# A change to a kernel

A Trainium2 kernel in raw Bass. Each change is traced through the code before it is run; then its result is given, and at the end why.

## The inputs

From the reference program:

~~~python
kernel_name = 'mk_sandwich_d1_jaxref_r4_f4a655'
~~~

The reference program's inputs, by name, type and shape:

~~~text
L0_attn_x: float32 [4, 1024, 256]
L0_attn_norm_w: float32 [256]
L0_attn_in_proj_w: float32 [256, 1024]
L0_attn_conv_w: float32 [512, 1, 4]
L0_attn_dt_w: float32 [512, 512]
L0_attn_dt_b: float32 [512]
L0_attn_A_log: float32 [512, 16]
L0_attn_B_w: float32 [512, 16]
L0_attn_C_w: float32 [512, 16]
L0_attn_D_skip: float32 [512]
L0_attn_out_proj_w: float32 [512, 256]
L0_ffn_gate_w: float32 [256, 8]
L0_ffn_Wg: float32 [8, 256, 704]
L0_ffn_Wu: float32 [8, 256, 704]
L0_ffn_Wd: float32 [8, 704, 256]
L0_ffn_Sg: float32 [256, 352]
L0_ffn_Su: float32 [256, 352]
L0_ffn_Sd: float32 [352, 256]
~~~

## The kernel

This version passes the check below. Parts that the changes do not touch are left out, as marked.

~~~python
from contextlib import ExitStack
import concourse.bass as bass
from concourse import mybir
F32 = mybir.dt.float32
I32 = mybir.dt.int32
U32 = mybir.dt.uint32
ALU = mybir.AluOpType
ACT = mybir.ActivationFunctionType
AX = mybir.AxisListType
P = 128
DM = 256
DI = 512
NS = 16
TAPS = 4
E = 8
TOPK = 2
FI = 704
SI = 352
NTOK = 4096
CH = 512
NCH = NTOK // CH
J = CH // P
KD = DM // P
ND = DI // P
# ... lines 25 to 30 stand in the diff
FIT = [(t * P, min(P, FI - t * P)) for t in range((FI + P - 1) // P)]
NSI = len(SIT)
# ... lines 33 to 46 left out
    for loop in range(-2, NCH + 2):
# ... lines 48 to 52 left out
def build(nc, x, norm_w, in_proj_w, conv_w, dt_w, dt_b, A_log, B_w, C_w, D_skip, out_proj_w,
          gate_w, Wg, Wu, Wd, Sg, Su, Sd, out):
# ... lines 55 to 64 stand in the diff
        def sbp(name, shape, dt=F32):
# ... lines 66 to 84 stand in the diff
        def bank(name):
            return ctx.enter_context(nc.psum_tensor(name, [P, 512], F32))
# ... lines 87 to 89 left out
        w_out = sb("w_out", [P, ND, DM])
# ... lines 91 to 107 left out
        st = sb("st", [P, J, 6])
        mv = sb("mv", [P, J, 2])
        va = sb("va", [P, J])
        r0 = sb("r0", [P, J])
        tn = sb("tn", [P, J])
# ... lines 113 to 123 left out
        bb = sb("bb", [P, NB, CH])
        hh = sb("hh", [P, 2, ND, CH])
        hl = sb("hl", [P, NS, ND])
        hs = sb("hs", [P, 2, CH])
        yT = [sb(f"yT{i}", [P, J, DI]) for i in range(2)]
        xr = sb("xr", [P, J, DM])
        st2 = sb("st2", [P, J, 6])
        mv2 = sb("mv2", [P, J, 2])
        va2 = sb("va2", [P, J])
        r2 = sb("r2", [P, J])
# ... lines 134 to 140 stand in the diff
        ix = sb("ix", [P, J, E], U32)
        ixf = sb("ixf", [P, J, TOPK])
        oh = sb("oh", [P, TOPK, J, E])
        mm_ = sb("mm_", [P, J + 1, E])
# ... lines 145 to 151 stand in the diff
        posl = sb("posl", [P, J, TOPK], U32)
        sgs = sb("sgs", [P, NSI, CH])
        sh = on
        cnt = sb("cnt", [P, E])
        cnti = sb("cnti", [P, E], I32)
        nti = sb("nti", [P, E], I32)
# ... lines 158 to 175 stand in the diff
        A = [bank(f"A{i}") for i in range(NQ)]
        full = [sem(f"full{i}") for i in range(NQ)]
        free = [sem(f"free{i}") for i in range(NQ)]
        s_w = sem("s_w"); s_w2 = sem("s_w2"); s_c = sem("s_c"); s_id = sem("s_id"); s_cst = sem("s_cst"); s_an = sem("s_an")
        s_x = sem("s_x"); s_p0v = sem("s_p0v"); s_p0r = sem("s_p0r"); s_p0n = sem("s_p0n"); s_xn = sem("s_xn")
        s_ln = sem("s_ln"); s_sil = sem("s_sil"); s_ssil = sem("s_ssil"); s_dt = sem("s_dt"); s_u = sem("s_u")
        s_bb = sem("s_bb"); s_bs = sem("s_bs"); s_bl = [sem(f"s_bl{i}") for i in range(NR)]; s_a = sem("s_a"); s_scan = sem("s_scan")
        s_ht = sem("s_ht"); s_y = sem("s_y"); s_hl = sem("s_hl")
        s_xr = sem("s_xr"); s_o1 = sem("s_o1"); s_o2 = sem("s_o2"); s_o3 = sem("s_o3"); s_x1 = sem("s_x1")
        s_l1 = sem("s_l1"); s_l2 = sem("s_l2"); s_l3 = sem("s_l3"); s_xf = sem("s_xf"); s_x1s = sem("s_x1s")
        s_hd = sem("s_hd"); s_ex = sem("s_ex"); s_ln0 = sem("s_ln0"); s_ln1 = sem("s_ln1"); s_ln2 = sem("s_ln2")
# ... lines 187 to 193 stand in the diff
            return full[PLACE[name, c][0]]
        def freesem(name, c):
# ... lines 196 to 206 left out
        def summed(e, m):
            if m % J:
                e.wait_ge(s_y, (J - 1) * (m // J) + m % J)
            else:
# ... lines 211 to 229 stand in the diff
                    e.wait_ge(s_xn, J * c)
                e.dma_start(xp[:], rows_of(x_rows, c)).then_inc(s_x, 16)
        def sp_proj(e, k, c):
            if k == 37:
                emptied(e, "bT", c)
                e.dma_start(b_d[c * NS:(c + 1) * NS, :], bT[0:NS, :]).then_inc(s_bs, 16)
        def sp_post(e, k, c):
            if k == 1:
                e.dma_start(xr[:], rows_of(x_rows, c)).then_inc(s_xr, 16)
            if k == 35:
                e.wait_ge(s_x1, c + 1)
                e.dma_start(rows_of(x1_d, c), xr[:]).then_inc(s_x1s, 16)
            if k == SLOTS - 1:
                e.wait_ge(s_xf, J * (c + 1))
                e.wait_ge(s_x1s, 16 * (c + 1))
        def sp_row(e, c, n):
# ... lines 246 to 250 left out
            e.dma_start(br[:, n % NR, :], b_d[c * NS + n:c * NS + n + 1, :].broadcast_to([P, CH])).then_inc(s_bl[n % NR], 16)
        def sp_main(e, c, k):
            if k % ND == 0:
                n = k // ND + AHEAD_ROW // ND
                if n < NS:
# ... lines 256 to 261 stand in the diff
            e.dma_start(w_gt[:], gate_w.rearrange("(k p) n -> p k n", p=P)).then_inc(s_w2, 16)
            e.dma_start(w_sg[:], Sg.rearrange("(k p) n -> p k n", p=P)).then_inc(s_w2, 16)
            e.dma_start(w_su[:], Su.rearrange("(k p) n -> p k n", p=P)).then_inc(s_w2, 16)
            for t, (i0, n) in enumerate(SIT):
                e.dma_start(w_sd[0:n, t, :], Sd[i0:i0 + n, :]).then_inc(s_w2, 16)
# ... lines 267 to 488 left out
        def act_post(e, k, c):
# ... lines 490 to 495 left out
            if k == 25:
                e.wait_ge(s_o1, c + 1)
                e.activation(r2[:], va2[:], ACT.Ln).then_inc(s_ln1, 1)
                e.wait_ge(s_ln1, c + 1)
                e.activation(r2[:], r2[:], ACT.Exp, scale=-0.5).then_inc(s_o2, 1)
            if k == 32:
                e.wait_ge(s_o3, c + 1)
                for j in range(J):
                    i = e.activation(on[:, j, :], on[:, j, :], ACT.Identity, scale=r2[:, j:j + 1], bias=nmr2[:, j:j + 1])
                i.then_inc(s_on, 1)
            if k == 39:
                e.wait_ge(s_l1, c + 1)
                e.activation(r2[:], va2[:], ACT.Ln).then_inc(s_ln2, 1)
                e.wait_ge(s_ln2, c + 1)
                e.activation(r2[:], r2[:], ACT.Exp, scale=-0.5).then_inc(s_l2, 1)
            if k == 45:
                if c:
# ... lines 513 to 519 stand in the diff
                    e.copy(xfT[:, h, :], at(f"xfT{h}", c)[:]).then_inc(freesem(f"xfT{h}", c), 1)
            if k == 58:
                e.wait_ge(s_m, c + 1)
                e.activation(e2[:], dif[:], ACT.Exp).then_inc(s_e2, 1)
# ... lines 524 to 590 left out
        def dve_post(e, k, c):
# ... lines 592 to 635 left out
            if k == 56:
                e.wait_ge(s_cr, 4 * c + 3)
                for kk in range(TOPK):
                    i = e.tensor_tensor(oh[:, kk, :, :], iota_e[:].unsqueeze(1).broadcast_to([P, J, E]),
                                        ixf[:, :, kk:kk + 1].broadcast_to([P, J, E]), ALU.is_equal)
                i.then_inc(s_cr, 1)
            if k == 59:
                filled(e, "rank", c)
                e.tensor_tensor(pos8[:], at("rank", c)[:, 0:J * E].rearrange("p (j e) -> p j e", e=E),
                                base[:].unsqueeze(1).broadcast_to([P, J, E]), ALU.add).then_inc(s_cp, 1)
            if k == 60:
                e.wait_ge(s_cp, 3 * c + 1)
                e.tensor_tensor(base[:], base[:], at("rank", c)[:, J * E:(J + 1) * E], ALU.add).then_inc(freesem("rank", c), 1)
            if k == 62:
# ... lines 650 to 656 stand in the diff
            for t, (i0, n) in enumerate(SIT):
                if k == (60, 61, SLOTS + 1)[t]:
                    e.wait_ge(s_ssil, NSI * c + t + 1)
                    filled(e, f"su{t}", c)
                    e.tensor_tensor(sgs[0:n, t, :], sgs[0:n, t, :], at(f"su{t}", c)[0:n, :], ALU.mult).then_inc(freesem(f"su{t}", c), 1)
        def dve_scan(e, c, k):
# ... lines 663 to 673 left out
            e.tensor_tensor_scan(hh[:, n % 2, d, :], bA[g % NA][:], bb[:, k % NB, :], hl[:, n, d:d + 1] if c % 2 else 0.0,
                                 ALU.mult, ALU.add).then_inc(s_scan, 1)
        def dve_sum(e, c, k):
# ... lines 677 to 683 left out
            if n == 1:
                if d == 1:
                    emptied(e, "bc", c)
                e.tensor_scalar(yy[:, d, :], bH[g % NH][:], cm, None, ALU.mult).then_inc(s_y, 1)
            else:
                summed(e, g - 2 * ND)
                e.scalar_tensor_tensor(out=yy[:, d, :], in0=bH[g % NH][:], scalar=cm, in1=yy[:, d, :],
                                       op0=ALU.mult, op1=ALU.add).then_inc(s_y, 1)
        def table_ends(e):
# ... lines 693 to 695 left out
            e.tensor_copy(tif[:], tii[:]).then_inc(s_te, 1)
            e.wait_ge(s_te, 1)
            e.tensor_scalar(padf[:], base[:], iopf[:, 0:1], None, ALU.add)
            e.tensor_tensor(cnt[:], base[:], capf[:], ALU.subtract).then_inc(s_te, 1)
            e.wait_ge(s_te, 2)
            e.tensor_copy(padi[:], padf[:]).then_inc(s_pad, 1)
            e.tensor_scalar(cnti[:], cnt[:], float(P - 1), None, ALU.add).then_inc(s_te, 1)
            e.wait_ge(s_te, 3)
            e.tensor_single_scalar(nti[:], cnti[:], P.bit_length() - 1, ALU.arith_shift_right).then_inc(s_te, 1)
            e.wait_ge(s_te, 4)
# ... lines 706 to 734 stand in the diff
                if c:
                    e.wait_ge(s_xn, J * c)
                e.tensor_scalar(va[:], mv[:, :, 1], 1.0 + EPS_RMS, EPS_LN * EPS_RMS, ALU.mult, ALU.add).then_inc(s_p0v, 1)
            if k == 54:
                newton(e, s_p0r, s_nx, s_p0n, c, mv, va, r0, tn, nmr)
        def pool_proj(e, k, c):
            par = c % 2
            if k == 5:
                if c:
                    filled(e, "cv3", c - 1)
                if c % 2:
                    e.tensor_copy(xin[:, :, 0:TAPS - 1], xin[:, :, CH:CH + TAPS - 1]).then_inc(s_hd, 1)
                else:
                    e.memset(xin[:, :, 0:TAPS - 1], 0.0).then_inc(s_hd, 1)
            for m in range(ND):
                if k == (43, 47, 51, 56)[m]:
                    e.wait_ge(s_ln, ND * c + m + 1)
                    e.tensor_tensor(dt[par][:, m, :], dt[par][:, m, :], u[par][:, m, :], ALU.add).then_inc(s_dt, 1)
                if k == (44, 48, 52, 57)[m]:
                    e.wait_ge(s_dt, ND * c + m + 1)
                    emptied(e, f"cv{m}", c)
                    e.tensor_tensor(u[par][:, m, :], dt[par][:, m, :], xc[par][:, m, :], ALU.mult).then_inc(s_u, 1)
        def pool_post(e, k, c):
            if k == 24:
                e.wait_ge(s_co, 3 * c + 3)
                if c:
                    e.wait_ge(s_xf, J * c)
                e.tensor_scalar(va2[:], mv2[:, :, 1], 1.0, EPS_LN, ALU.mult, ALU.add).then_inc(s_o1, 1)
            if k == 28:
                newton(e, s_o2, s_no, s_o3, c, mv2, va2, r2, tn2, nmr2)
            if k == 37:
                e.wait_ge(s_cl, 2 * c + 2)
                e.tensor_scalar(va2[:], mv2[:, :, 1], 1.0, EPS_LN, ALU.mult, ALU.add).then_inc(s_l1, 1)
            if k == 41:
                newton(e, s_l2, s_nl, s_l3, c, mv2, va2, r2, tn2, nmr2)
            if k == 55:
# ... lines 771 to 776 stand in the diff
            if k == 61:
                e.wait_ge(s_e2, c + 1)
                e.tensor_scalar(e2p[:], e2[:], 1.0, None, ALU.add)
                e.wait_ge(s_cp, 3 * c + 1)
                for kk in range(TOPK):
                    i = e.tensor_tensor(prd[:, kk, :, :], oh[:, kk, :, :], pos8[:], ALU.mult)
                i.then_inc(s_cp, 1)
            if k == SLOTS:
                e.wait_ge(s_cp, 3 * c + 3)
# ... lines 786 to 795 stand in the diff
                e.tensor_tensor(xr[:].rearrange("p j d -> p (j d)"), xr[:].rearrange("p j d -> p (j d)"),
                                on[:].rearrange("p j d -> p (j d)"), ALU.add).then_inc(s_x1, 1)
            for j in range(J):
# ... lines 799 to 804 stand in the diff
        def pool_input(e, c, k):
# ... lines 806 to 813 left out
            e.tensor_tensor(bb[:, k % NB, :], u[c % 2][:, d, :], br[:, n % NR, :], ALU.mult).then_inc(s_bb, 1)
# ... lines 815 to 821 left out
        def pool_last(e, c, n):
            e.wait_ge(s_scan, c * SLOTS + n * ND + ND)
            e.tensor_copy(hl[:, n, :], hh[:, n % 2, :, CH - 1]).then_inc(s_hl, 1)
        block = ctx.enter_context(nc.Block())
        @block.sync
        def _(e):
# ... lines 828 to 834 left out
            e.dma_start(dskip[:], D_skip.rearrange("(k p) -> p k", p=P), allow_slow_non_contiguous=True).then_inc(s_w, 16)
# ... lines 836 to 841 stand in the diff
                for k in range(SLOTS):
# ... lines 843 to 848 left out
                    if loop + 2 < NCH:
# ... lines 850 to 855 stand in the diff
            e.memset(below[:], 1.0).then_inc(s_c, 1)
            e.memset(ones[:], 1.0).then_inc(s_c, 1)
# ... lines 858 to 871 stand in the diff
                    for k in range(AHEAD_POOL):
# ... lines 873 to 886 left out
            e.wait_ge(s_pad, 1)
            for x_ in range(E):
                e.indirect_dma_start(out=xs_d, out_offset=bass.IndirectOffsetOnAxis(ap=padi[:, x_:x_ + 1], axis=0),
                                     in_=zro[:], in_offset=None).then_inc(s_padd, 16)
# ... lines 891 to 893 left out
        def _(e):
# ... lines 895 to 900 left out
            for loop in range(-2, NCH + 2):
# ... lines 902 to 904 left out
                for k in range(SLOTS):
# ... lines 906 to 916 left out
                    if loop + 2 < NCH:
# ... lines 918 to 924 stand in the diff
                    if 0 <= loop < NCH or loop == NCH and k < ND:
# ... lines 926 to 935 left out
                    if loop + 2 < NCH:
# ... lines 937 to 950 stand in the diff
            i.then_inc(s_cst, 1)
            e.wait_ge(s_cst, 4)
            for loop in range(-2, NCH + 2):
                for k in range(SLOTS):
# ... lines 955 to 966 left out
                    if loop == NCH + 1 and k == 4:
# ... lines 968 to 974 stand in the diff
        def bank(name):
# ... lines 976 to 1017 stand in the diff
            for f in range(2):
                for k in range(KD):
                    i = e.matmul(banks[f][:, 0:FH], xtT[:, t % 2, k, :], w[:, bass.ds(ex * (KD * FI) + (k * FI + f * FH), FH)],
# ... lines 1021 to 1033 left out
        def pe_turn_h(e, t):
# ... lines 1035 to 1038 left out
            for q, (i0, n) in enumerate(FIT):
                b, o = (bHA, q) if q < NB4 else (bHB, q - NB4)
# ... lines 1041 to 1051 stand in the diff
            e.wait_ge(s_kb, t + 1)
            if t:
                e.wait_ge(s_yt, t)
            else:
                e.wait_ge(s_zr, 2)
            for q in range(NF):
# ... lines 1058 to 1145 stand in the diff
            n = NF - 1
            for x_ in range(E):
                o = x_ * KD * FI
                e.dma_start(w_g[:, o:o + KD * FI].rearrange("p (k n) -> p k n", k=KD), Wg[x_].rearrange("(k p) n -> p k n", p=P)).then_inc(s_wt, 16)
                e.dma_start(w_u[:, o:o + KD * FI].rearrange("p (k n) -> p k n", k=KD), Wu[x_].rearrange("(k p) n -> p k n", p=P)).then_inc(s_wt, 16)
                o = x_ * NF * DM
# ... lines 1152 to 1183 stand in the diff
            ex = None
            for t in range(NT + 1):
                last = ex
                if t < NT:
# ... lines 1188 to 1202 left out
        def _(e):
            for t in range(-1, NT + 1):
# ... lines 1205 to 1211 left out
                if t >= 1:
                    e.wait_ge(s_th, t)
                    if t >= 3:
                        e.wait_ge(s_dn, t - 2)
                    e.copy(hT[:, (t - 1) % 2, 0:NB4, :].rearrange("p k q -> p (k q)"), bHA[:]).then_inc(s_ka, 1)
                if t + 1 < NT:
                    e.wait_ge(s_tx, t + 2)
                    if t + 1 >= 2:
# ... lines 1220 to 1237 stand in the diff
                        e.wait_ge(s_dn, t - 2)
                    for q in range(NB4, NF):
# ... lines 1240 to 1242 left out
                if t < NT:
# ... lines 1244 to 1247 left out
                    for f in range(2):
                        i = e.tensor_tensor(hm[:, t % 2, f * FH:(f + 1) * FH], sgm[:, t % 2, f * FH:(f + 1) * FH], bU[f][:, 0:FH], ALU.mult)
                    i.then_inc(s_h, 1)
                if t:
# ... lines 1252 to 1260 stand in the diff
def kernel(**inputs):
    import numpy as _np
# ... lines 1263 to 1275 left out
~~~

## The check

Each version is built for the chip and then run in the instruction-level simulator with its race detector on. The run must end, and the outputs must be finite and agree with the reference within bounds. A version can fail by a data race, a semaphore race, a deadlock, NaN or inf, wrong values, a read of memory that it has not written, or a refusal by the build. The simulator fills memory that was never written with NaN and refuses most reads of bytes that still belong to an earlier tile.

## Change 1, to the kernel above

~~~diff
--- before.py
+++ after.py
@@ -25,6 +25,9 @@
 SLOTS = NS * ND
 CAP = NTOK + P
 NT = NTOK * TOPK // P + E - 1
+RW = DM + 8
+TOK, P1, P2, I1 = DM, DM + 1, DM + 2, DM + 3
+SPARE = E * CAP
 EPS_LN = 1e-5
 EPS_RMS = 1e-6
 SIT = [(t * P, min(P, SI - t * P)) for t in range((SI + P - 1) // P)]
@@ -55,10 +58,9 @@
     x_rows = x.rearrange("b t d -> (b t) d")
     out_rows = out.rearrange("b t d -> (b t) d")
     x1_d = nc.dram_tensor("x1_scratch", (NTOK, DM), F32).ap()
-    sh_d = nc.dram_tensor("shared_scratch", (NTOK, DM), F32).ap()
-    xs_d = nc.dram_tensor("expert_in_scratch", (E * CAP, DM), F32).ap()
+    sh_d = nc.dram_tensor("sum_scratch", (NTOK + P, DM), F32).ap()
+    xs_d = nc.dram_tensor("expert_in_scratch", (SPARE + E * P, RW), F32).ap()
     b_d = nc.dram_tensor("b_scratch", (NCH * NS, CH), F32).ap()
-    ys_d = nc.dram_tensor("expert_out_scratch", (NT * P, DM), F32).ap()
     with ExitStack() as top:
         def sem(name):
             return top.enter_context(nc.semaphore(name))
@@ -66,19 +68,28 @@
             return top.enter_context(nc.sbuf_tensor(name, shape, dt))
         ident = sbp("ident", [P, P])
         base = sbp("base", [P, E])
-        posi = sbp("posi", [P, NTOK // P, TOPK], U32)
-        posa = sbp("posa", [P, NTOK // P, TOPK])
-        expa = sbp("expa", [P, NTOK // P, TOPK])
-        gat = sbp("gat", [P, NTOK // P, TOPK])
         padi = sbp("padi", [P, E], U32)
         iota_e = sbp("iota_e", [P, E])
-        off = sbp("off", [P, E])
+        te = sbp("te", [P, NT + 1])
         tab = sbp("tab", [1, 2, NT + 1], I32)
         phase1(nc, sem, x_rows, norm_w, in_proj_w, conv_w, dt_w, dt_b, A_log, B_w, C_w, D_skip,
-               out_proj_w, gate_w, Sg, Su, Sd, b_d, x1_d, sh_d, xs_d, ident, base, posa, expa, gat, padi, iota_e, off, tab)
-        phase2(nc, sem, Wg, Wu, Wd, x1_d, sh_d, xs_d, ys_d, out_rows, ident, iota_e, off, posa, expa, posi, gat, tab)
+               out_proj_w, gate_w, Sg, Su, Sd, b_d, x1_d, sh_d, xs_d, ident, base, padi, iota_e, te, tab)
+        phase2(nc, sem, Wg, Wu, Wd, x1_d, sh_d, xs_d, out_rows, ident, te, tab)
+def newton(e, s_in, s_chain, s_out, c, m, v, r, t, nm):
+    n = 4 * c
+    e.wait_ge(s_in, c + 1)
+    e.tensor_scalar(nm[:], m[:, :, 0], -1.0, None, ALU.mult)
+    e.tensor_tensor(t[:], r[:], r[:], ALU.mult).then_inc(s_chain, 1)
+    e.wait_ge(s_chain, n + 1)
+    e.tensor_tensor(t[:], t[:], v[:], ALU.mult).then_inc(s_chain, 1)
+    e.wait_ge(s_chain, n + 2)
+    e.tensor_scalar(t[:], t[:], -0.5, 1.5, ALU.mult, ALU.add).then_inc(s_chain, 1)
+    e.wait_ge(s_chain, n + 3)
+    e.tensor_tensor(r[:], r[:], t[:], ALU.mult).then_inc(s_chain, 1)
+    e.wait_ge(s_chain, n + 4)
+    e.tensor_tensor(nm[:], nm[:], r[:], ALU.mult).then_inc(s_out, 1)
 def phase1(nc, sem, x_rows, norm_w, in_proj_w, conv_w, dt_w, dt_b, A_log, B_w, C_w, D_skip,
-           out_proj_w, gate_w, Sg, Su, Sd, b_d, x1_d, sh_d, xs_d, ident, base, posa, expa, gat, padi, iota_e, off, tab):
+           out_proj_w, gate_w, Sg, Su, Sd, b_d, x1_d, sh_d, xs_d, ident, base, padi, iota_e, te, tab):
     with ExitStack() as ctx:
         def sb(name, shape, dt=F32):
             return ctx.enter_context(nc.sbuf_tensor(name, shape, dt))
@@ -134,7 +145,7 @@
         tn2 = sb("tn2", [P, J])
         nmr2 = sb("nmr2", [P, J])
         on = sb("on", [P, J, DM])
-        xf = sb("xf", [P, J, DM])
+        xf = sb("xf", [P, J, RW])
         xfT = sb("xfT", [P, KD, CH])
         lg = sb("lg", [P, J, E])
         mx = sb("mx", [P, J, E])
@@ -145,7 +156,6 @@
         dif = sb("dif", [P, J])
         e2 = sb("e2", [P, J])
         e2p = sb("e2p", [P, J])
-        p1 = sb("p1", [P, J])
         pos8 = sb("pos8", [P, J, E])
         prd = sb("prd", [P, TOPK, J, E])
         posf = sb("posf", [P, J, TOPK])
@@ -158,18 +168,17 @@
         ntf = sb("ntf", [P, E])
         one8 = sb("one8", [P, E])
         cum = sb("cum", [P, E])
-        tot = sb("tot", [1, 1])
         capf = sb("capf", [P, E])
-        tii = sb("tii", [1, NT + 1], I32)
-        tif = sb("tif", [1, NT + 1])
-        ge = sb("ge", [1, NT + 1, E - 1])
-        gn = sb("gn", [1, NT + 1, E - 1])
-        te = sb("te", [1, NT + 1])
+        tii = sb("tii", [P, NT + 1], I32)
+        tif = sb("tif", [P, NT + 1])
+        ge = sb("ge", [P, NT + 1, E])
+        gn = sb("gn", [1, NT + 1, E])
+        tr = sb("tr", [1, NT + 1])
         tp = sb("tp", [1, NT + 1])
         iop = sb("iop", [P, 1], I32)
         iopf = sb("iopf", [P, 1])
         padf = sb("padf", [P, E])
-        zro = sb("zro", [P, DM])
+        zro = sb("zro", [P, RW])
         bA = [bank(f"bA{i}") for i in range(NA)]
         bH = [bank(f"bH{i}") for i in range(NH)]
         bY = bank("bY")
@@ -187,7 +196,7 @@
         s_cx = sem("s_cx"); s_nx = sem("s_nx"); s_co = sem("s_co"); s_no = sem("s_no"); s_cl = sem("s_cl"); s_nl = sem("s_nl")
         s_cr = sem("s_cr"); s_cp = sem("s_cp"); s_te = sem("s_te"); s_on = sem("s_on"); s_rt = sem("s_rt"); s_hs = sem("s_hs"); s_ya = sem("s_ya"); s_y0 = sem("s_y0")
         s_m = sem("s_m"); s_e2 = sem("s_e2"); s_pos = sem("s_pos"); s_sc = sem("s_sc"); s_shs = sem("s_shs")
-        s_pad = sem("s_pad"); s_padd = sem("s_padd")
+        s_pad = sem("s_pad"); s_padd = sem("s_padd"); s_z = sem("s_z"); s_tk = sem("s_tk")
         def at(name, c):
             return A[PLACE[name, c][0]]
         def fullsem(name, c):
@@ -211,19 +220,6 @@
                 e.wait_ge(s_hs, m // J + 1)
         def rows_of(d, c):
             return d[c * CH:(c + 1) * CH, :].rearrange("(j p) d -> p j d", p=P)
-        def newton(e, s_in, s_chain, s_out, c, m, v, r, t, nm):
-            n = 4 * c
-            e.wait_ge(s_in, c + 1)
-            e.tensor_scalar(nm[:], m[:, :, 0], -1.0, None, ALU.mult)
-            e.tensor_tensor(t[:], r[:], r[:], ALU.mult).then_inc(s_chain, 1)
-            e.wait_ge(s_chain, n + 1)
-            e.tensor_tensor(t[:], t[:], v[:], ALU.mult).then_inc(s_chain, 1)
-            e.wait_ge(s_chain, n + 2)
-            e.tensor_scalar(t[:], t[:], -0.5, 1.5, ALU.mult, ALU.add).then_inc(s_chain, 1)
-            e.wait_ge(s_chain, n + 3)
-            e.tensor_tensor(r[:], r[:], t[:], ALU.mult).then_inc(s_chain, 1)
-            e.wait_ge(s_chain, n + 4)
-            e.tensor_tensor(nm[:], nm[:], r[:], ALU.mult).then_inc(s_out, 1)
         def sp_lead(e, k, c):
             if k == 44:
                 if c:
@@ -256,6 +252,11 @@
                     sp_row(e, c, n)
                 elif c + 1 < NCH:
                     sp_row(e, c + 1, n - NS)
+        def spare_rows(e):
+            e.wait_ge(s_id, 3)
+            e.dma_start(sh_d[NTOK:NTOK + P, :], zro[:, 0:DM]).then_inc(s_z, 16)
+            for x_ in range(E):
+                e.dma_start(xs_d[SPARE + x_ * P:SPARE + (x_ + 1) * P, :], zro[:]).then_inc(s_z, 16)
         def late_weights(e):
             e.dma_start(w_dt[:], dt_w.rearrange("(k p) n -> p k n", p=P)).then_inc(s_w2, 16)
             e.dma_start(w_out[:], out_proj_w.rearrange("(k p) n -> p k n", p=P)).then_inc(s_w2, 16)
@@ -513,7 +514,7 @@
                     e.wait_ge(s_sc, 16 * J * TOPK * c)
                 e.wait_ge(s_l3, c + 1)
                 for j in range(J):
-                    e.activation(xf[:, j, :], xr[:, j, :], ACT.Identity, scale=r2[:, j:j + 1], bias=nmr2[:, j:j + 1]).then_inc(s_xf, 1)
+                    e.activation(xf[:, j, 0:DM], xr[:, j, :], ACT.Identity, scale=r2[:, j:j + 1], bias=nmr2[:, j:j + 1]).then_inc(s_xf, 1)
             for h in range(KD):
                 if k == 48 + h:
                     filled(e, f"xfT{h}", c)
@@ -650,7 +651,7 @@
                 e.wait_ge(s_cp, 3 * c + 2)
                 if c:
                     e.wait_ge(s_rt, c)
-                e.reciprocal(p1[:], e2p[:])
+                e.reciprocal(xf[:, :, P1], e2p[:])
                 for kk in range(TOPK):
                     i = e.tensor_reduce(posf[:, :, kk], prd[:, kk, :, :], AX.X, ALU.add)
                 i.then_inc(s_cp, 1)
@@ -706,29 +707,22 @@
             e.tensor_copy(ntf[:], nti[:]).then_inc(s_te, 1)
             e.wait_ge(s_te, 5)
             e.tensor_tensor_scan(cum[:], one8[:], ntf[:], 0.0, ALU.mult, ALU.add).then_inc(s_te, 1)
+        def table_tiles(e):
+            each = [P, NT + 1, E]
             e.wait_ge(s_te, 6)
-            e.tensor_scalar(tot[:], cum[0:1, E - 1:E], -1.0, None, ALU.add)
-            e.tensor_tensor(off[:], cum[:], ntf[:], ALU.subtract).then_inc(s_te, 1)
+            e.tensor_tensor(ge[:], tif[:].unsqueeze(2).broadcast_to(each), cum[:].unsqueeze(1).broadcast_to(each), ALU.is_ge).then_inc(s_te, 1)
+            each = [1, NT + 1, E]
             e.wait_ge(s_te, 7)
-            e.tensor_scalar(tif[:], tif[:], tot[:, 0:1], None, ALU.min)
-            e.tensor_scalar(off[:], off[:], float(P), None, ALU.mult).then_inc(s_te, 1)
+            e.tensor_reduce(te[:], ge[:], AX.X, ALU.add)
+            e.tensor_tensor(gn[:], ge[0:1], ntf[0:1].unsqueeze(1).broadcast_to(each), ALU.mult).then_inc(s_te, 1)
             e.wait_ge(s_te, 8)
-            e.tensor_tensor(off[:], off[:], capf[:], ALU.subtract).then_inc(s_te, 1)
-        def table_tiles(e):
-            each = [1, NT + 1, E - 1]
+            e.tensor_scalar(tab[:, 0, :], te[0:1], float(E - 1), None, ALU.min)
+            e.tensor_scalar(tr[:], te[0:1], float(CAP), None, ALU.mult)
+            e.tensor_reduce(tp[:], gn[:], AX.X, ALU.add).then_inc(s_te, 1)
             e.wait_ge(s_te, 9)
-            e.tensor_tensor(ge[:], tif[:].unsqueeze(2).broadcast_to(each), cum[0:1, 0:E - 1].unsqueeze(1).broadcast_to(each), ALU.is_ge).then_inc(s_te, 1)
+            e.tensor_tensor(tp[:], tif[0:1], tp[:], ALU.subtract).then_inc(s_te, 1)
             e.wait_ge(s_te, 10)
-            e.tensor_reduce(te[:], ge[:], AX.X, ALU.add)
-            e.tensor_tensor(gn[:], ge[:], ntf[0:1, 0:E - 1].unsqueeze(1).broadcast_to(each), ALU.mult).then_inc(s_te, 1)
-            e.wait_ge(s_te, 11)
-            e.tensor_copy(tab[:, 0, :], te[:])
-            e.tensor_reduce(tp[:], gn[:], AX.X, ALU.add).then_inc(s_te, 1)
-            e.wait_ge(s_te, 12)
-            e.tensor_scalar(te[:], te[:], float(CAP), None, ALU.mult)
-            e.tensor_tensor(tp[:], tif[:], tp[:], ALU.subtract).then_inc(s_te, 1)
-            e.wait_ge(s_te, 13)
-            e.scalar_tensor_tensor(out=tab[:, 1, :], in0=tp[:], scalar=float(P), in1=te[:], op0=ALU.mult, op1=ALU.add)
+            e.scalar_tensor_tensor(out=tab[:, 1, :], in0=tp[:], scalar=float(P), in1=tr[:], op0=ALU.mult, op1=ALU.add)
         def pool_lead(e, k, c):
             if k == 50:
                 e.wait_ge(s_cx, 2 * c + 2)
@@ -771,6 +765,9 @@
                 e.wait_ge(s_cr, 4 * c + 2)
                 e.tensor_tensor(dif[:], mx[:, :, 1], mx[:, :, 0], ALU.subtract)
                 e.tensor_copy(ixf[:], ix[:, :, 0:TOPK]).then_inc(s_cr, 1)
+            if k == 50:
+                e.wait_ge(s_xf, J * (c + 1))
+                e.iota(xf[:].bitcast(I32)[:, :, TOK], [[P, J]], base=c * CH, channel_multiplier=1).then_inc(s_tk, 1)
             if k == 57:
                 e.wait_ge(s_cr, 4 * c + 4)
                 e.tensor_tensor(mm_[:, 0:J, :], oh[:, 0, :, :], oh[:, 1, :, :], ALU.add).then_inc(s_m, 1)
@@ -786,10 +783,8 @@
                 if c:
                     e.wait_ge(s_sc, 16 * J * TOPK * c)
                 e.tensor_copy(posl[:], posf[:]).then_inc(s_pos, 1)
-                e.tensor_copy(gat[:, c * J:(c + 1) * J, 0], p1[:])
-                e.tensor_tensor(gat[:, c * J:(c + 1) * J, 1], e2[:], p1[:], ALU.mult)
-                e.tensor_copy(posa[:, c * J:(c + 1) * J, :], posf[:])
-                e.tensor_copy(expa[:, c * J:(c + 1) * J, :], ixf[:]).then_inc(s_rt, 1)
+                e.tensor_tensor(xf[:, :, P2], e2[:], xf[:, :, P1], ALU.mult)
+                e.tensor_copy(xf[:, :, I1], ixf[:, :, 0]).then_inc(s_rt, 1)
             if k == 33:
                 e.wait_ge(s_on, c + 1)
                 e.wait_ge(s_xr, 16 * (c + 1))
@@ -799,6 +794,8 @@
                 if k == SLOTS + 2 + 2 * j:
                     e.wait_ge(s_pos, c + 1)
                     e.wait_ge(s_xf, J * (c + 1))
+                    e.wait_ge(s_rt, c + 1)
+                    e.wait_ge(s_tk, c + 1)
                     for kk in range(TOPK):
                         e.indirect_dma_start(out=xs_d, out_offset=bass.IndirectOffsetOnAxis(ap=posl[:, j, kk:kk + 1], axis=0),
                                              in_=xf[:, j, :], in_offset=None).then_inc(s_sc, 16)
@@ -836,6 +833,8 @@
             for loop in range(-2, NCH + 2):
                 if loop == -1:
                     late_weights(e)
+                if loop == 2:
+                    spare_rows(e)
                 if loop == 0:
                     for n in range(AHEAD_ROW // ND):
                         sp_row(e, 0, n)
@@ -850,6 +849,7 @@
                         sp_lead(e, k, loop + 2)
             e.wait_ge(s_x1s, 16 * NCH)
             e.wait_ge(s_shs, 16 * NCH)
+            e.wait_ge(s_z, 16 * (E + 1))
         @block.gpsimd
         def _(e):
             e.memset(ident[:], 0.0).then_inc(s_c, 1)
@@ -858,14 +858,16 @@
             e.memset(zro[:], 0.0).then_inc(s_c, 1)
             e.memset(one8[:], 1.0).then_inc(s_c, 1)
             e.memset(mm_[:, J, :], 0.0).then_inc(s_c, 1)
+            e.memset(xf[:, :, DM:], 0.0).then_inc(s_c, 1)
             e.iota(iota_i[:], [[1, E]], base=0, channel_multiplier=0).then_inc(s_c, 1)
             e.iota(capi[:], [[CAP, E]], base=0, channel_multiplier=0).then_inc(s_c, 1)
             e.iota(iop[:], [[0, 1]], base=0, channel_multiplier=1).then_inc(s_c, 1)
             e.iota(tii[:], [[1, NT + 1]], base=0, channel_multiplier=0).then_inc(s_c, 1)
-            e.wait_ge(s_c, 10)
+            e.wait_ge(s_c, 11)
+            e.iota(zro[:].bitcast(I32)[:, TOK:TOK + 1], [[0, 1]], base=NTOK, channel_multiplier=1).then_inc(s_id, 1)
             e.affine_select(out=ident[:], in_=ident[:], compare_op=ALU.not_equal, fill=1.0, base=0, pattern=[[-1, P]], channel_multiplier=1).then_inc(s_id, 1)
             e.affine_select(out=below[:], in_=below[:], compare_op=ALU.is_gt, fill=0.0, base=0, pattern=[[1, P]], channel_multiplier=-1).then_inc(s_id, 1)
-            e.wait_ge(s_id, 2)
+            e.wait_ge(s_id, 3)
             e.wait_ge(s_cst, 4)
             for loop in range(-2, NCH + 2):
                 if loop == 0:
@@ -918,7 +920,7 @@
                         act_lead(e, k, loop + 2)
         @block.tensor
         def _(e):
-            e.wait_ge(s_id, 2)
+            e.wait_ge(s_id, 3)
             e.wait_ge(s_cst, 4)
             for loop in range(-2, NCH + 2):
                 for k in range(SLOTS):
@@ -937,14 +939,14 @@
                         pe_lead(e, k, loop + 2)
         @block.vector
         def _(e):
-            e.wait_ge(s_c, 10)
+            e.wait_ge(s_c, 11)
             e.wait_ge(s_w, 16 * 8)
             for k in range(KD):
                 i = e.tensor_scalar(w_in[:, k, :], w_in[:, k, :], w_nm[:, k:k + 1], None, ALU.mult)
             i.then_inc(s_cst, 1)
             e.tensor_copy(iota_e[:], iota_i[:]).then_inc(s_cst, 1)
             e.tensor_copy(base[:], capi[:]).then_inc(s_cst, 1)
-            e.wait_ge(s_id, 2)
+            e.wait_ge(s_id, 3)
             for d in range(ND):
                 for k in range(TAPS):
                     i = e.tensor_scalar(w_tap[:, d, k, :], ident[:], w_cv[:, d, k:k + 1], None, ALU.mult)
@@ -968,7 +970,7 @@
                         table_ends(e)
                     if loop == NCH + 1 and k == 5:
                         table_tiles(e)
-def phase2(nc, sem, Wg, Wu, Wd, x1_d, sh_d, xs_d, ys_d, out_rows, ident, iota_e, off, posa, expa, posi, gat, tab):
+def phase2(nc, sem, Wg, Wu, Wd, x1_d, sh_d, xs_d, out_rows, ident, te, tab):
     with ExitStack() as ctx:
         def sb(name, shape, dt=F32):
             return ctx.enter_context(nc.sbuf_tensor(name, shape, dt))
@@ -976,42 +978,37 @@
             return ctx.enter_context(nc.psum_tensor(name, [P, 512], F32))
         NF = len(FIT)
         NB4 = 4
-        UT = 2
+        NX = 4
+        UT = 4
         NU = NTOK // P // UT
-        R = 4
         w_g = sb("w_g", [P, E * KD * FI])
         w_u = sb("w_u", [P, E * KD * FI])
         w_d = sb("w_d", [P, E * NF * DM])
-        xt = sb("xt", [P, 2, DM])
+        xt = sb("xt", [P, NX, RW])
         xtT = sb("xtT", [P, 2, KD, P])
         sgm = sb("sgm", [P, 2, FI])
         hm = sb("hm", [P, 2, FI])
         hT = sb("hT", [P, 2, NF, P])
         yt = sb("yt", [P, 2, DM])
+        gt = sb("gt", [P, 2])
+        x1s = sb("x1s", [P, NU, UT, DM])
         bX = bank("bX"); bG = [bank("bG0"), bank("bG1")]; bU = [bank("bU0"), bank("bU1")]
         bHA = bank("bHA"); bHB = bank("bHB"); bD = bank("bD")
         s_wt = sem("s_wt")
-        s_in = [sem("s_in0"), sem("s_in1")]
+        s_in = [sem(f"s_in{i}") for i in range(NX)]
         s_tx = sem("s_tx"); s_kx = sem("s_kx"); s_g = sem("s_g"); s_gu = sem("s_gu"); s_si = sem("s_si"); s_h = sem("s_h")
         s_th = sem("s_th"); s_ka = sem("s_ka"); s_kb = sem("s_kb"); s_dn = sem("s_dn"); s_yt = sem("s_yt"); s_ys = sem("s_ys")
-        gidx = sb("gidx", [P, R, UT, TOPK], U32)
-        gwt = sb("gwt", [P, R, UT, TOPK])
-        yg = sb("yg", [P, R, TOPK, UT, DM])
-        x1u = sb("x1u", [P, R, UT, DM])
-        shu = sb("shu", [P, R, UT, DM])
-        ou = sb("ou", [P, R, UT, DM])
+        acc = w_g[:, 0:NU * UT * DM].rearrange("p (u j d) -> p u j d", u=NU, j=UT)
         st = sb("st3", [P, UT, 6])
-        mv = sb("mv3", [P, R, UT, 2])
-        va = sb("va3", [P, R, UT])
-        rr = sb("rr3", [P, R, UT])
+        mv = sb("mv3", [P, NU, UT, 2])
+        va = sb("va3", [P, NU, UT])
+        rr = sb("rr3", [P, NU, UT])
         tn = sb("tn3", [P, UT])
-        nm = sb("nm3", [P, R, UT])
-        adj = sb("adj", [P, NTOK // P * TOPK])
-        s_zr = sem("s_zr"); s_gi = sem("s_gi"); s_rows = sem("s_rows"); s_or = sem("s_or"); s_fl = sem("s_fl")
-        s_yg = [sem(f"s_yg{b}") for b in range(R)]
-        s_xu = [sem(f"s_xu{b}") for b in range(R)]
-        s_out = [sem(f"s_out{b}") for b in range(R)]
-        s_f1 = sem("s_f1"); s_f2 = sem("s_f2"); s_f3 = sem("s_f3"); s_f4 = sem("s_f4"); s_f5 = sem("s_f5")
+        nm = sb("nm3", [P, NU, UT])
+        s_zr = sem("s_zr"); s_gm = sem("s_gm"); s_gt = sem("s_gt")
+        s_x1u = sem("s_x1u"); s_acc = [sem(f"s_acc{u}") for u in range(NU)]; s_out = sem("s_out")
+        s_st = sem("s_st"); s_va = sem("s_va"); s_rl = sem("s_rl"); s_rr = sem("s_rr"); s_nn = sem("s_nn"); s_nm = sem("s_nm")
+        s_no3 = sem("s_no3"); s_o = sem("s_o")
         def pe_expert(e, t):
             return e.value_load(tab[0:1, 0, t:t + 1], min_val=0, max_val=E - 1)
         def pe_inner(e, ex, t, w, banks, s_):
@@ -1041,11 +1038,11 @@
                 i = e.transpose(b[0:n, o * P:(o + 1) * P], hm[:, t % 2, i0:i0 + n], ident[:])
             i.then_inc(s_th, 1)
         def pe_turn_in(e, t):
-            e.wait_ge(s_in[t % 2], 16 * (t // 2 + 1))
+            e.wait_ge(s_in[t % NX], 16 * (t // NX + 1))
             if t:
                 e.wait_ge(s_kx, t)
             for k in range(KD):
-                i = e.transpose(bX[:, k * P:(k + 1) * P], xt[:, t % 2, k * P:(k + 1) * P], ident[:])
+                i = e.transpose(bX[:, k * P:(k + 1) * P], xt[:, t % NX, k * P:(k + 1) * P], ident[:])
             i.then_inc(s_tx, 1)
         def pe_down(e, t, ex):
             e.wait_ge(s_ka, t + 1)
@@ -1058,88 +1055,48 @@
                 i = e.matmul(bD[:, 0:DM], hT[:, t % 2, q, :], w_d[:, bass.ds(ex * (NF * DM) + q * DM, DM)],
                              start=(q == 0), stop=(q == NF - 1))
             i.then_inc(s_dn, 1)
-        def pool_gather(e, t):
-            b = t % R
-            if t >= R:
-                e.wait_ge(s_f1, t - R + 1)
-            e.tensor_copy(gidx[:, b, :, :], posi[:, t * UT:(t + 1) * UT, :]).then_inc(s_gi, 1)
-            e.tensor_copy(gwt[:, b, :, :], gat[:, t * UT:(t + 1) * UT, :]).then_inc(s_gi, 1)
-            e.wait_ge(s_gi, 2 * t + 2)
-            for k in range(TOPK):
-                for q in range(UT):
-                    e.indirect_dma_start(out=yg[:, b, k, q, :], out_offset=None, in_=ys_d,
-                                         in_offset=bass.IndirectOffsetOnAxis(ap=gidx[:, b, q, k:k + 1], axis=0)).then_inc(s_yg[b], 16)
-        def unit_rows(d, t):
-            return d[t * UT * P:(t + 1) * UT * P, :].rearrange("(j p) d -> p j d", p=P)
-        def dve_unit(e, t):
-            b, b1 = t % R, (t - 1) % R
-            now, before = t < NU, 1 <= t <= NU
-            r = rr[:, b1, :]
-            if now:
-                e.wait_ge(s_xu[b], 32 * (t // R + 1))
-                e.wait_ge(s_gi, 2 * t + 2)
-                e.wait_ge(s_yg[b], 16 * UT * TOPK * (t // R + 1))
-                for q in range(UT):
-                    e.scalar_tensor_tensor(out=shu[:, b, q, :], in0=yg[:, b, 0, q, :], scalar=gwt[:, b, q, 0:1],
-                                           in1=shu[:, b, q, :], op0=ALU.mult, op1=ALU.add)
-                e.drain()
-                for q in range(UT):
-                    e.scalar_tensor_tensor(out=shu[:, b, q, :], in0=yg[:, b, 1, q, :], scalar=gwt[:, b, q, 1:2],
-                                           in1=shu[:, b, q, :], op0=ALU.mult, op1=ALU.add)
-            if before:
-                e.wait_ge(s_f2, t)
-                e.tensor_tensor(tn[:], r, r, ALU.mult)
-            e.drain()
-            if now:
-                for q in range(UT):
-                    e.bn_stats(st[:, q, :], shu[:, b, q, :])
-            if before:
-                e.tensor_tensor(tn[:], tn[:], va[:, b1, :], ALU.mult)
-            e.drain()
-            if now:
-                for q in range(UT):
-                    e.bn_aggr(mv[:, b, q, :], st[:, q, :])
-            if before:
-                e.tensor_scalar(tn[:], tn[:], -0.5, 1.5, ALU.mult, ALU.add)
-            e.drain()
-            if now:
-                e.tensor_scalar(va[:, b, :], mv[:, b, :, 1], EPS_LN, None, ALU.add).then_inc(s_f1, 1)
-            if before:
-                e.tensor_tensor(r, r, tn[:], ALU.mult)
-                e.drain()
-                e.scalar_tensor_tensor(out=nm[:, b1, :], in0=mv[:, b1, :, 0], scalar=-1.0, in1=r, op0=ALU.mult, op1=ALU.mult).then_inc(s_f3, 1)
+        def dve_gate(e, t):
+            x_ = xt[:, t % NX, :]
+            g = gt[:, t % 2:t % 2 + 1]
+            e.wait_ge(s_in[t % NX], 16 * (t // NX + 1))
             if t >= 2:
-                b2 = (t - 2) % R
-                e.wait_ge(s_f4, t - 1)
-                e.tensor_tensor(ou[:, b2, :, :].rearrange("p j d -> p (j d)"), x1u[:, b2, :, :].rearrange("p j d -> p (j d)"),
-                                ou[:, b2, :, :].rearrange("p j d -> p (j d)"), ALU.add).then_inc(s_f5, 1)
-        def act_root(e, t):
-            b = t % R
-            e.wait_ge(s_f1, t + 1)
-            e.activation(rr[:, b, :], va[:, b, :], ACT.Ln).then_inc(s_fl, 1)
-            e.wait_ge(s_fl, t + 1)
-            e.activation(rr[:, b, :], rr[:, b, :], ACT.Exp, scale=-0.5).then_inc(s_f2, 1)
-        def act_norm(e, t):
-            b = t % R
-            e.wait_ge(s_f3, t + 1)
-            if t >= R:
-                e.wait_ge(s_out[b], 16 * (t // R))
+                e.wait_ge(s_yt, t - 1)
+            e.tensor_scalar(g, x_[:, I1:I1 + 1], te[:, t:t + 1], x_[:, P1:P1 + 1], ALU.is_equal, ALU.mult).then_inc(s_gm, 1)
+            e.wait_ge(s_gm, t + 1)
+            e.tensor_tensor(g, g, x_[:, P2:P2 + 1], ALU.max).then_inc(s_gt, 1)
+        def unit_rows(d, u):
+            return d[u * UT * P:(u + 1) * UT * P, :].rearrange("(j p) d -> p j d", p=P)
+        def dve_stats(e, u):
+            e.wait_ge(s_acc[u], 16)
+            if u:
+                e.wait_ge(s_st, 2 * u)
             for q in range(UT):
-                i = e.activation(ou[:, b, q, :], shu[:, b, q, :], ACT.Identity, scale=rr[:, b, q:q + 1], bias=nm[:, b, q:q + 1])
-            i.then_inc(s_f4, 1)
-        def output_rows(e):
-            pa, ea = (t[:].rearrange("p t k -> p (t k)") for t in (posa, expa))
-            each = [P, NTOK // P * TOPK, E]
-            adj8 = yg[:, 0, 0, :, :].rearrange("p q (t e) -> p (q t) e", e=E)
-            e.tensor_tensor(adj8, ea.unsqueeze(2).broadcast_to(each), iota_e[:].unsqueeze(1).broadcast_to(each), ALU.is_equal).then_inc(s_or, 1)
-            e.wait_ge(s_or, 1)
-            e.tensor_tensor(adj8, adj8, off[:].unsqueeze(1).broadcast_to(each), ALU.mult).then_inc(s_or, 1)
-            e.wait_ge(s_or, 2)
-            e.tensor_reduce(adj[:], adj8, AX.X, ALU.add).then_inc(s_or, 1)
-            e.wait_ge(s_or, 3)
-            e.tensor_tensor(pa, pa, adj[:], ALU.add).then_inc(s_or, 1)
-            e.wait_ge(s_or, 4)
-            e.tensor_copy(posi[:].rearrange("p t k -> p (t k)"), pa).then_inc(s_rows, 1)
+                i = e.bn_stats(st[:, q, :], acc[:, u, q, :])
+            i.then_inc(s_st, 1)
+            e.wait_ge(s_st, 2 * u + 1)
+            for q in range(UT):
+                i = e.bn_aggr(mv[:, u, q, :], st[:, q, :])
+            i.then_inc(s_st, 1)
+        def dve_out(e, u):
+            e.wait_ge(s_x1u, 16 * NU)
+            for q in range(UT):
+                if q % 2 == 0:
+                    e.wait_ge(s_no3, UT * u + q + 2)
+                    e.tensor_tensor(x1s[:, u, q:q + 2, :].rearrange("p j d -> p (j d)"), x1s[:, u, q:q + 2, :].rearrange("p j d -> p (j d)"),
+                                    acc[:, u, q:q + 2, :].rearrange("p j d -> p (j d)"), ALU.add).then_inc(s_o, 1)
+        def pool_stats(e, u):
+            e.wait_ge(s_st, 2 * u + 2)
+            e.tensor_scalar(va[:, u, :], mv[:, u, :, 1], 1.0, EPS_LN, ALU.mult, ALU.add).then_inc(s_va, 1)
+            newton(e, s_rr, s_nn, s_nm, u, mv[:, u], va[:, u], rr[:, u], tn, nm[:, u])
+        def act_root(e, u):
+            e.wait_ge(s_va, u + 1)
+            e.activation(rr[:, u, :], va[:, u, :], ACT.Ln).then_inc(s_rl, 1)
+            e.wait_ge(s_rl, u + 1)
+            e.activation(rr[:, u, :], rr[:, u, :], ACT.Exp, scale=-0.5).then_inc(s_rr, 1)
+        def act_norm(e, u):
+            e.wait_ge(s_nm, u + 1)
+            for q in range(UT):
+                e.activation(acc[:, u, q, :], acc[:, u, q, :], ACT.Identity, scale=rr[:, u, q:q + 1], bias=nm[:, u, q:q + 1]).then_inc(s_no3, 1)
         block = ctx.enter_context(nc.Block())
         @block.sync
         def _(e):
@@ -1152,32 +1109,35 @@
                 e.dma_start(w_d[:, o:o + n * DM].rearrange("p (k n) -> p k n", k=n), Wd[x_][0:n * P, :].rearrange("(k p) n -> p k n", p=P)).then_inc(s_wt, 16)
                 e.dma_start(w_d[0:FI - n * P, o + n * DM:o + NF * DM], Wd[x_][n * P:FI, :]).then_inc(s_wt, 16)
                 e.wait_ge(s_wt, 64 * (x_ + 1))
-            for t in range(NU + R):
-                if t >= R:
-                    e.wait_ge(s_f5, t - R + 1)
-                    e.dma_start(unit_rows(out_rows, t - R), ou[:, t % R, :, :]).then_inc(s_out[t % R], 16)
-                if t < NU:
-                    e.dma_start(x1u[:, t % R, :, :], unit_rows(x1_d, t)).then_inc(s_xu[t % R], 16)
-                    e.dma_start(shu[:, t % R, :, :], unit_rows(sh_d, t)).then_inc(s_xu[t % R], 16)
-            for b in range(R):
-                e.wait_ge(s_out[b], 16 * NU // R)
+            for u in range(NU):
+                e.dma_start(x1s[:, u, :, :], unit_rows(x1_d, u)).then_inc(s_x1u, 16)
+            e.wait_ge(s_dn, NT)
+            e.wait_ge(s_ys, 16 * NT)
+            for u in range(NU):
+                e.dma_start(acc[:, u, :, :], unit_rows(sh_d, u)).then_inc(s_acc[u], 16)
+            for u in range(NU):
+                e.wait_ge(s_o, UT // 2 * (u + 1))
+                e.dma_start(unit_rows(out_rows, u), x1s[:, u, :, :]).then_inc(s_out, 16)
+            e.wait_ge(s_out, 16 * NU)
         @block.gpsimd
         def _(e):
             for t in range(-1, NT + 1):
                 if t + 1 < NT:
-                    if t + 1 >= 2:
-                        e.wait_ge(s_tx, t)
-                    row = e.value_load(tab[0:1, 1, t + 1:t + 2], min_val=0, max_val=E * CAP - P)
-                    e.dma_start(xt[:, (t + 1) % 2, :], xs_d[bass.ds(row, P), :]).then_inc(s_in[(t + 1) % 2], 16)
+                    if t + 1 >= NX:
+                        e.wait_ge(s_tx, t + 2 - NX)
+                        e.wait_ge(s_gt, t + 2 - NX)
+                        e.wait_ge(s_ys, 16 * (t + 2 - NX))
+                    row = e.value_load(tab[0:1, 1, t + 1:t + 2], min_val=0, max_val=SPARE + (E - 1) * P)
+                    e.dma_start(xt[:, (t + 1) % NX, :], xs_d[bass.ds(row, P), :]).then_inc(s_in[(t + 1) % NX], 16)
                 if t >= 1:
+                    e.wait_ge(s_in[(t - 1) % NX], 16 * ((t - 1) // NX + 1))
                     e.wait_ge(s_yt, t)
                     if t >= 2:
                         e.wait_ge(s_ys, 16 * (t - 1))
-                    e.dma_start(ys_d[(t - 1) * P:t * P, :], yt[:, (t - 1) % 2, :]).then_inc(s_ys, 16)
-            e.wait_ge(s_ys, 16 * NT)
-            e.wait_ge(s_rows, 1)
-            for t in range(NU):
-                pool_gather(e, t)
+                    e.indirect_dma_start(out=sh_d, out_offset=bass.IndirectOffsetOnAxis(ap=xt[:].bitcast(U32)[:, (t - 1) % NX, TOK:TOK + 1], axis=0),
+                                         in_=yt[:, (t - 1) % 2, :], in_offset=None, compute_op=ALU.add).then_inc(s_ys, 16)
+            for u in range(NU):
+                pool_stats(e, u)
         @block.tensor
         def _(e):
             pe_turn_in(e, 0)
@@ -1220,18 +1180,19 @@
                         e.wait_ge(s_gu, t)
                     e.copy(xtT[:, (t + 1) % 2, :, :].rearrange("p k q -> p (k q)"), bX[:, 0:KD * P]).then_inc(s_kx, 1)
             e.preload_act_table_set(LOGEXP)
-            for t in range(NU + 1):
-                if t < NU:
-                    act_root(e, t)
-                if t:
-                    act_norm(e, t - 1)
+            for u in range(NU + 1):
+                if u < NU:
+                    act_root(e, u)
+                if u:
+                    act_norm(e, u - 1)
         @block.vector
         def _(e):
             n = FIT[NF - 1][1]
             e.memset(hT[n:P, :, NF - 1, :], 0.0).then_inc(s_zr, 1)
             e.memset(w_d[n:P, :].rearrange("p (x k m) -> p x k m", x=E, k=NF)[:, :, NF - 1, :], 0.0).then_inc(s_zr, 1)
-            output_rows(e)
             for t in range(NT + 1):
+                if t < NT:
+                    dve_gate(e, t)
                 if t:
                     e.wait_ge(s_th, t)
                     if t >= 3:
@@ -1252,9 +1213,13 @@
                     e.wait_ge(s_dn, t)
                     if t >= 3:
                         e.wait_ge(s_ys, 16 * (t - 2))
-                    e.tensor_copy(yt[:, (t - 1) % 2, :], bD[:, 0:DM]).then_inc(s_yt, 1)
-            for t in range(NU + 2):
-                dve_unit(e, t)
+                    e.wait_ge(s_gt, t)
+                    e.tensor_scalar(yt[:, (t - 1) % 2, :], bD[:, 0:DM], gt[:, (t - 1) % 2:(t - 1) % 2 + 1], None, ALU.mult).then_inc(s_yt, 1)
+            for u in range(NU + 2):
+                if u < NU:
+                    dve_stats(e, u)
+                if u >= 2:
+                    dve_out(e, u - 2)
 _INS = ["L0_attn_x", "L0_attn_norm_w", "L0_attn_in_proj_w", "L0_attn_conv_w", "L0_attn_dt_w", "L0_attn_dt_b",
         "L0_attn_A_log", "L0_attn_B_w", "L0_attn_C_w", "L0_attn_D_skip", "L0_attn_out_proj_w",
         "L0_ffn_gate_w", "L0_ffn_Wg", "L0_ffn_Wu", "L0_ffn_Wd", "L0_ffn_Sg", "L0_ffn_Su", "L0_ffn_Sd"]
~~~

### Trace

1. Hunks in order.
- Constants RW=264, TOK/P1/P2/I1 = 256..259, SPARE = E*CAP.
- DRAM: `sh_d` grows to 4224 rows, `xs_d` to SPARE + 1024 rows of 264, `ys_d` goes.
- Outer tiles `posi`, `posa`, `expa`, `gat`, `off` go; `te` moves out. `newton` moves to module level.
- Phase 1: `xf` and `zro` widen; `ge`, `gn` get E columns; `p1`, `tot` go; sems `s_z`, `s_tk` added; `spare_rows` added; `s_c` 10→11, `s_id` 2→3; the tile table is rewritten.
- Pool and DVE write token, gates and top-1 index into `xf`.
- Phase 2: four `xt` slots, `dve_gate`, a gate on the `yt` evacuation, an indirect accumulate into `sh_d`, `acc` aliased on `w_g`, new tail over 8 units of 4 tiles.

2. Start-up counts. `s_c`: ident, below, ones, zro, one8, mm_, xf make 7, four iotas make 11; the printed waits say 11. `s_id`: the zro iota plus two `affine_select` make 3; printed waits say 3. The zro iota follows `e.wait_ge(s_c, 11)`, so the memset landed first. The start of the ACT block is left out.

3. Who writes the extra `xf` columns? `e.memset(xf[:, :, DM:], 0.0)` fills 256..263. TOK is the iota at k=50: base c*512, step 128 over j, +1 per partition, which is the row order of `rows_of`. P1 is DVE's reciprocal, P2 and I1 are Pool's at k=SLOTS. The scatter waits `s_pos`, `s_xf`, `s_rt`, `s_tk`, each at c+1 chunks. Pool's P2 write waits `s_cp` 3c+3, which DVE raises on a reduce behind the reciprocal in its FIFO, so that increment covers P1.

4. Can the new column writes hit the previous chunk's scatter still reading `xf`? TOK: the iota waits `s_xf` J*(c+1), and ACT made that after `e.wait_ge(s_sc, 16 * J * TOPK * c)`. P1: the reciprocal waits `s_cp` 3c+2, raised by Pool after `s_e2` c+1, raised by ACT at k=58, after its own k=45 wait on `s_sc`. P2 and I1 wait on `s_sc` directly. All four ordered.

5. Does Pool's wait at k=50 stall a cycle? ACT's k=45 work needs `s_l3`, which Pool emits at k=41, and scatters of an earlier chunk, issued by late k=72 at most, that is slot 8 of this loop. The printed lines show no circle.

6. Table. `ge` waits 6 (cum), raises 7; `te` and `gn` follow, 8; `tab[:,0]`, `tr`, `tp`, 9; the subtraction, 10; then `tab[:,1]`. Values: NT = 64+7 = 71. For a tile of expert x, te = x, tp is the tile number within x, row = x*4224 + tp*128. Past the total, te = 8, row = 33792 + (t-total)*128; total is at least 64, so t=70 gives at most 6*128 over SPARE. `spare_rows` fills eight such blocks, and max_val is SPARE+896. Expert index is clamped by min with 7. All these are below 2^24.

7. Is every row of a loaded tile written? Real rows come from the scatters, up to 127 trailing rows from the zro pads with tokens 4096+p, dummies from the spare blocks. All 264 columns are written each time. `sh_d` rows 4096..4223 get zeros. SP ends on `s_z` 16*9 for nine DMAs.

8. Does `spare_rows` on SP collide with Pool scatters to `xs_d`? The rows differ: the scatters and pads stay below SPARE, since each expert holds at most 4096 tokens plus 128 pads. A detector that took an indirect output as the whole tensor would object; the Trainium skill does not say how the detector treats it. By the actual bytes nothing overlaps.

9. Gate. First op: (I1 == te)*P1, then max with P2. With e2 = exp(second-first) ≤ 1, P1 ≥ P2, so top-1 gives P1, otherwise P2. Pads have P1=P2=0, giving zero. Two fp32 [P,1] scalars share a dtype. The second op waits `s_gm` t+1. `gt[t%2]` reuse waits `s_yt` t-1, tile t-2's consumer.

10. `xt` slots. Pool t=3 loads tile 4 into slot 0 after `s_tx` 1, `s_gt` 1, `s_ys` 16: all three readers of tile 0. Scatter 0 was issued at t=1, so there is no self-wait. At t=69 the load of tile 70 needs 67 scatters; those were issued by t=67. DVE at iteration t needs load t, issued at Pool iteration t-1 before that iteration's scatter, and its `s_ys` 16*(t-3) comes from scatters fed by earlier `s_yt`. No cycle. One load per slot semaphore is in flight.

11. The accumulate. The DMA page warns that duplicate destinations within one DMA lose additions, and that accumulates in flight together do too. Within a tile one expert sees a token once, and pads use 4096+p, distinct. A tail tile mixes both without overlap. Between tiles, `e.wait_ge(s_ys, 16 * (t - 1))` makes each wait for the one before. It is issued from Pool, as that page requires for accumulation. Token bits travel unchanged because no cast occurs; the `bitcast(U32)` reads an [P,1] column after an `s_in` wait. `yt` reuse: t=3 waits `s_ys` 16, tile 0's scatter.

12. `acc` on `w_g`: 8*4*256 = 8192 of 11264 columns. SP loads it after `s_dn` 71, past every gate matmul, and `s_ys` 16*71, past every addition to `sh_d`. Each unit has its own semaphore.

13. Tail. u=0: `bn_stats` raises `s_st` 1, `bn_aggr` 2; Pool waits 2, raises `s_va`; ACT Ln, Exp, `s_rr`; `newton` with n=4u, `s_nm`; ACT norm raises `s_no3` 1..4; DVE waits 2 and 4, raises `s_o` to 2; SP waits 2. u=7: `s_st` 16, `s_no3` 32, `s_o` 16. ACT does root(u) before norm(u-1); root(u) needs only Pool's stats, which follow newton(u-1), itself fed by root(u-1). DVE's out(u-2) needs root(u-1), fed by stats already issued. `tn` reuse follows the wait for chain n+4. `x1s` is read after all eight loads.

14. Space in phase 2: weights 139264 B, `x1s` 32768, other working tiles about 26500, outer about 1500, near 200000 of about 212,800. Phase 1 does not grow on balance: 1056 B of outer tiles leave, against roughly 1030 added. Semaphores rise by about three.

15. Weighing: no fault follows from the printed lines. The riskiest new access is the read-modify-write on `sh_d`, closed by `e.wait_ge(s_ys, 16 * (t - 1))` with unique tokens per tile. What remains is the detector's view of the spare rows, and the left-out ACT start. The forecast is a pass.

Verdict before the run: it passes the check (chance of passing: 83 in 100).

### Result

The version passed the check. It also gave the right result on a Trainium2 chip.

## Why change 1 passed

A near version read memory that it had not written, or went out of bounds:

~~~text
RuntimeError: Attempt to read data for sbuf tensor xf (id: 67) accessed memory that's partially uninitialized
~~~

From that version to this one:

~~~diff
--- before.py
+++ after.py
@@ -859,9 +859,10 @@
             e.memset(one8[:], 1.0).then_inc(s_c, 1)
             e.memset(mm_[:, J, :], 0.0).then_inc(s_c, 1)
+            e.memset(xf[:, :, DM:], 0.0).then_inc(s_c, 1)
             e.iota(iota_i[:], [[1, E]], base=0, channel_multiplier=0).then_inc(s_c, 1)
             e.iota(capi[:], [[CAP, E]], base=0, channel_multiplier=0).then_inc(s_c, 1)
             e.iota(iop[:], [[0, 1]], base=0, channel_multiplier=1).then_inc(s_c, 1)
             e.iota(tii[:], [[1, NT + 1]], base=0, channel_multiplier=0).then_inc(s_c, 1)
-            e.wait_ge(s_c, 10)
+            e.wait_ge(s_c, 11)
             e.iota(zro[:].bitcast(I32)[:, TOK:TOK + 1], [[0, 1]], base=NTOK, channel_multiplier=1).then_inc(s_id, 1)
             e.affine_select(out=ident[:], in_=ident[:], compare_op=ALU.not_equal, fill=1.0, base=0, pattern=[[-1, P]], channel_multiplier=1).then_inc(s_id, 1)
@@ -939,5 +940,5 @@
         @block.vector
         def _(e):
-            e.wait_ge(s_c, 10)
+            e.wait_ge(s_c, 11)
             e.wait_ge(s_w, 16 * 8)
             for k in range(KD):
~~~

The easiest place to break is the widened row. `xf` is now `[P, J, RW]` with RW = 264, while the activation fills only `xf[:, j, 0:DM]`, columns 0 to 255. The chunk work then writes four more: TOK 256, P1 257, P2 258 and I1 259. Columns 260 to 263 have no other writer, yet the scatter sends `in_=xf[:, j, :]`, all 264.

`e.memset(xf[:, :, DM:], 0.0)` supplies them once before the loops. Pool's `s_c` and `s_id` waits follow it, and DVE's `e.wait_ge(s_c, 11)` puts it before the P1 write. No later write touches the four columns, so they stay zero for every chunk.

The near version lacks that memset and counts 10. Its message, "sbuf tensor xf ... partially uninitialized", fits a row with 260 written columns and four unwritten. The message names no instruction; the reader is likely the first scatter. The deciding rule is the check's, borne out by the message: unwritten SBUF memory may as a rule not be read by a DMA, even if nobody uses the value.

The additions into `sh_d` also hold. The DMA skill page says accumulates in flight on the same bytes lose writes; `e.wait_ge(s_ys, 16 * (t - 1))` keeps one in flight, with distinct tokens inside a tile.

The trace in hindsight. The forecast was right. Step 3 decided it with "fills 256..263", and step 7 carried the full 264 columns into the loaded tiles, though neither singled out 260 to 263 as having no other writer. Step 10 is false in "its `s_ys` 16*(t-3)": the code has `e.wait_ge(s_ys, 16 * (t - 2))`, 16 at t=3. That scatter is issued at Pool iteration t-2, so the absence of a cycle stands. The other numbers recount. Step 2 leaves the ACT start open because its lines are not printed, and step 8 leaves open how the detector sees indirect outputs. The pass shows neither trips the simulator here; the chip run also gave the right result.

To carry over. When a row is widened and then moved whole by DMA, list the writer of every added column, padding included, and check that it is ordered before the first transfer.
